# A change to a kernel

A Trainium2 kernel in raw Bass. Each change is traced through the code before it is run; then its result is given, and at the end why.

## The inputs

The reference program's inputs, by name, type and shape:

~~~text
x: float32 [2048, 128]
adj: float32 [2048, 2048]
L0_gnn_W_proj: float32 [128, 128]
L0_gnn_b_proj: float32 [128]
L0_gnn_W_gcn: float32 [128, 128]
L0_gnn_b_gcn: float32 [128]
L0_ffn_Wg: float32 [128, 8]
L0_ffn_bg: float32 [8]
L0_ffn_bias: float32 [8]
L0_ffn_W1: float32 [8, 128, 256]
L0_ffn_b1: float32 [8, 256]
L0_ffn_W2: float32 [8, 256, 128]
L0_ffn_b2: float32 [8, 128]
L1_gnn_w: float32 [128, 128]
L1_ffn_ln1_w: float32 [128]
L1_ffn_ln2_w: float32 [128]
L1_ffn_wq: float32 [128, 128]
L1_ffn_wk: float32 [64, 128]
L1_ffn_wv: float32 [64, 128]
L1_ffn_wo: float32 [128, 128]
L1_ffn_router_w: float32 [8, 128]
L1_ffn_w1: float32 [8, 341, 128]
L1_ffn_w2: float32 [8, 128, 341]
L1_ffn_w3: float32 [8, 341, 128]
~~~

## The kernel

This version passes the check below. Parts that the changes do not touch are left out, as marked.

~~~python
from contextlib import ExitStack
import concourse.bass as bass
from concourse import mybir
F32 = mybir.dt.float32
F16 = mybir.dt.float16
BF16 = mybir.dt.bfloat16
I32 = mybir.dt.int32
ALU = mybir.AluOpType
ACT = mybir.ActivationFunctionType
AX_X = mybir.AxisListType.X
P = 128
T = 2048
D = 128
NT = T // P
CW = 512
NC = T // CW
TPC = CW // P
# ... lines 18 to 29 left out
NKV = 2
HD = 32
SX = 32.0
SW = 256.0
SH = 8.0
SQ = 8.0
STAGE = 99
class Chain:
    def __init__(self, eng, sem):
        self.eng, self.sem, self.done, self.here = eng, sem, 0, 0
# ... lines 40 to 44 left out
    def turn(self, i, per):
# ... lines 46 to 55 left out
def program(nc, x_in, adj_t, adj_in, w_proj, b_proj, w_gcn, b_gcn, f0_wg, f0_bg, f0_bias, f0_w1, f0_b1,
            f0_w2, f0_b2, g1_w, ln1, ln2, wq, wk, wv, wo, w_router, f1_w1, f1_w2, f1_w3, cos_t, sin_t, out):
    with ExitStack() as ctx:
# ... lines 59 to 62 left out
        A = sb("A", [P, NT, T])
# ... lines 64 to 66 left out
        R = sb("R", [P, 5 * T])
        xT = sb("xT", [P, T])
        ident = sb("ident", [P, P])
# ... lines 70 to 73 left out
        wmat = sb("wmat", [P, 3, P])
# ... lines 75 to 79 left out
        bst = sb("bst", [P, NT, 6])
# ... lines 81 to 84 left out
        dis = sb("dis", [P, NT])
# ... lines 86 to 120 left out
        hagg = R[:, 0:2 * CW].rearrange("p (b t) -> p b t", b=2)
        zs = R[:, 2 * CW:4 * CW].rearrange("p (b t) -> p b t", b=2)
        ez = R[:, 4 * CW:6 * CW].rearrange("p (b t) -> p b t", b=2)
        frow = R[:, 6 * CW:8 * CW].rearrange("p (b t) -> p b t", b=2)
        cos_sb = R[:, 2 * T:3 * T]
        sin_sb = R[:, 3 * T:4 * T]
# ... lines 127 to 130 left out
        WQ, WQR, WK, WKR, WV, WR = 0, 128, 256, 320, 384, 448
        o += 456
        A16 = A[:, :, :].bitcast(F16)
        KQ = 3 * HD
        def slot(c, j, n=1):
            return A[:, j:j + n, CW * c:CW * c + CW]
# ... lines 137 to 142 left out
        def values(t, kv):
            o = CW * (t // TPC) + NKV * HD * (t % TPC) + HD * kv
            return A[:, 3, o:o + HD]
        def q16(c, part):
            return half(c, 4, part)
        def k16(c, part):
            return half(c, 5, part)[0:NKV * HD]
        rope = slot(0, 6, 6)
# ... lines 151 to 157 stand in the diff
        m16 = A[:, 15, o + 16:o + 24].bitcast(F16).rearrange("p (h q) -> p h q", h=NH)
        o = 4 * T + 848
        ident_b = R[:, o:o + 64].bitcast(BF16)
        ident_h = R[:, o + 64:o + 128].bitcast(F16)
        mask_ts = R[:, o + 128:o + 192].bitcast(BF16)
        mask_st = R[:, o + 192:o + 256].bitcast(BF16)
        v13 = A[:, 6:10, 2 * CW:2 * CW + H1].rearrange("p (s m) h -> p s m h", s=2)
        v2 = A[:, 10:12, 2 * CW:2 * CW + 3 * D].rearrange("p s (k d) -> p s k d", k=3)
# ... lines 166 to 179 left out
        th, tl = xT16[:, 0:T], xT16[:, T:2 * T]
        ps = ctx.enter_context(nc.psum_tensor("ps", [P, 8, CW], F32))
# ... lines 182 to 247 left out
        s_hagg = sem("gnn1_aggregate_copied")
        s_z = sem("gnn1_product")
        s_zn = sem("gnn1_negative_part")
        s_ez = sem("gnn1_exp_ready")
        s_x3 = sem("gnn1_added")
        s_attw = sem("attention_weights_loaded")
        s_attws = sem("attention_weights_split")
        s_hn = sem("attention_rows_ready")
        s_qp = sem("query_product")
        s_kp = sem("key_product")
        s_vp = sem("value_product")
        s_qr = sem("query_rotated")
        s_kr = sem("key_rotated")
        s_qhi = sem("query_high_ready")
        s_khi = sem("key_high_ready")
        s_V = sem("values_ready")
        s_qlo = sem("query_low_ready")
        s_klo = sem("key_low_ready")
        s_mc = sem("masks_made")
        s_stack = [sem(f"queries_keys_stacked_chunk{i}") for i in range(NC)]
        s_rm = sem("row_max_bank_filled")
        s_rmf = sem("row_max_bank_read")
# ... lines 270 to 280 left out
        s_thi = sem("layer1_high_ready")
# ... lines 282 to 298 left out
        def first_step(c, j):
            return j == TPC * c + TPC - 1
        def last_step(c, j):
            return j == (TPC * c - 1 if c else 0)
        def max_units(c):
            return [("max", t, h, b) for t in range(TPC * c, TPC * c + TPC) for h in range(NH) for b in range(c + 1)]
# ... lines 305 to 311 stand in the diff
        unit_no = {}
        for what in max_units(0) + neg_units(0):
            unit_no[what] = len(unit_no)
# ... lines 315 to 329 stand in the diff
                        unit_no[what] = len(unit_no)
        for name in ("out", "tr", "logit"):
            unit_no[(name, NC - 1)] = len(unit_no)
        TAIL_BANK = 7
        EARLY, LATE = slice(0, NT - TPC), slice(NT - TPC, NT)
# ... lines 335 to 341 stand in the diff
        small = [
            (wmat[:, 2, :], g1_w), (cols[:, 1:2], b_gcn), (cols[:, 2:3], ln1), (cols[:, 3:4], ln2),
            (wg32[:, :], f0_wg), (gbias[:, 0, :], f0_bg.partition_broadcast(P)),
            (gbias[:, 1, :], f0_bias.partition_broadcast(P)), (b2_sb[:, :], f0_b2),
# ... lines 346 to 349 left out
        def pick(chain, dve, n, L, lg):
# ... lines 351 to 358 left out
            if n == 0:
                chain(dve.scalar_tensor_tensor(out=lg[:, 5], in0=hot, scalar=NEG, in1=L, op0=ALU.mult, op1=ALU.add))
        def combine_weights(chain, eng, w1, w2, lg):
            bc = lambda v: v.unsqueeze(2).broadcast_to([P, NT, 8])
            chain(eng.tensor_tensor(lg[:, 6], lg[:, 3], bc(w1), ALU.mult))
# ... lines 364 to 366 left out
        def _(sp):
# ... lines 368 to 370 left out
            for j in range(NT):
                sp.dma_start(A[:, j, :], adj_t[j]).then_inc(s_A[j], 16)
# ... lines 373 to 392 left out
            if STAGE >= 3:
                sp.wait_ge(s_add0, E0 * NC + 2)
                for dst, src in ((cos_sb, cos_t), (sin_sb, sin_t)):
                    for h in range(NH):
                        sp.dma_start(dst[HD * h:HD * h + HD, :], src).then_inc(s_attw, 16)
                for dst, src in ((wq32, wq), (wk32, wk), (wv32, wv), (wo32, wo), (wr32, w_router)):
                    sp.dma_start(dst, src).then_inc(s_attw, 16)
# ... lines 400 to 406 left out
            if STAGE >= 4:
                for c in range(NC):
                    for done, src, dst, heads, order in ((s_qlo, q16, queries, NH, (0, 1, 0)), (s_klo, k16, keys, NKV, (0, 0, 1))):
                        sp.wait_ge(done, c + 1)
# ... lines 411 to 425 left out
            else:
# ... lines 427 to 430 left out
                else:
                    sp.wait_ge(s_x3, NC)
# ... lines 433 to 435 left out
        def _(pool):
# ... lines 437 to 455 left out
            for j in range(1, NT):
                pool.wait_ge(s_A[j], 16)
                pool.tensor_tensor(asum, A[:, 0, :] if j == 1 else asum, A[:, j, :], ALU.add).then_inc(s_asum, 1)
# ... lines 459 to 470 left out
            def split_expert0(s, count, free):
# ... lines 472 to 479 left out
                pool.tensor_tensor(w1l[:, s], st_w1[:, s], w1h[:, s], ALU.subtract).then_inc(s_w1s, 1)
                chain(times(flat0(w2h, s), flat0(st_w2, s), 1))
                pool.tensor_tensor(w2l[:, s], st_w2[:, s], w2h[:, s], ALU.subtract).then_inc(s_w2, 1)
# ... lines 483 to 490 left out
            pool.tensor_tensor(dis[:, :], sm[:, 11, :], neg_half[:, :], ALU.pow).then_inc(s_dis, 1)
# ... lines 492 to 501 left out
            pool.tensor_copy(ident_h[:, :], ident[:, :]).then_inc(s_mc, 1)
            pool.wait_ge(s_mc, 1)
            for g in range(NC):
# ... lines 505 to 507 left out
                pool.tensor_tensor(rd[:, w], rstd[:, w], dis[:, w], ALU.mult).then_inc(s_rstd, 1)
            if STAGE < 4:
                return
            for g in range(NC):
# ... lines 512 to 522 left out
                last.then_inc(s_mc, 1)
                pool.wait_ge(s_mc, g + 2)
            pool.memset(v2[:, :, 2, :], 0.0).then_inc(s_tail, 1)
            chain(pool.tensor_scalar(factor[:, 3:4], cols[:, 3:4], SW, None, ALU.mult))
            def split_expert1(s, count, free):
# ... lines 528 to 533 left out
                pool.tensor_tensor(v13l[:, s], v13[:, s], v13h[:, s], ALU.subtract).then_inc(s_w13, 1)
                chain(times(flat0(v2h, s), flat0(v2, s), 1))
                pool.tensor_tensor(v2l[:, s], v2[:, s], v2h[:, s], ALU.subtract).then_inc(s_w22, 1)
# ... lines 537 to 549 left out
        def _(act):
            for dst, src in first:
                act.dma_start(dst, src).then_inc(s_first, 16)
            for dst, src in small:
                act.dma_start(dst, src).then_inc(s_small, 16)
# ... lines 555 to 561 left out
            def features(done):
                for g in range(NC):
                    act.activation(xT[:, CW * g:CW * g + CW], ps[:, g, :], ACT.Relu, bias=cols[:, 1:2]).then_inc(done, 1)
# ... lines 565 to 567 left out
            with many_entries(act):
                with act.Fori(0, NT) as i:
                    act.wait_ge(g_sq, i + 1)
                    act.activation(f_row, f_row, ACT.Tanh).then_inc(g_tanh, 1)
                    for q in range(4):
                        act.wait_ge(g_tr, 4 * i + q + 1)
                        act.wait_ge(g_mm, 4 * i + q + 1)
                        act.activation(rT[:, q % 2, :], ps[:, 6 + q % 2, :], ACT.Copy).then_inc(g_cp, 1)
                act.wait_ge(g_mm, 4 * NT + 2)
                features(g_feat)
            def high_parts(n):
                g = n % NC
                act.wait_ge(s_tr, NC + n + 1)
                act.activation(xh[:, CW * g:CW * g + CW], ps[:, n % 2 + 6, :], ACT.Copy, scale=SX).then_inc(s_xhi, 1)
# ... lines 582 to 586 left out
            def relu(i, gg, k):
# ... lines 588 to 591 left out
                act.activation(h32[:, u % 4, :], ps[:, H_BANKS[u % 4], :], ACT.Relu, bias=b1[:, s, k:k + 1],
                               scale=1.0 / (SX * SW))
                act.activation(hh_hi[:, gg % 4, k, :], ps[:, H_BANKS[u % 4], :], ACT.Relu, bias=b1s[:, s, k:k + 1],
                               scale=SH / (SX * SW)).then_inc(s_relu, 1)
            def bias2_copy(half):
                act.wait_ge(s_cT, half + 1)
                act.activation(combT[:, 2 * CW * half:2 * CW * half + 2 * CW], ps[0:8, 4:6, :], ACT.Copy).then_inc(s_cTc, 1)
# ... lines 599 to 613 left out
            if STAGE < 3:
                return
            def aggregate_copy(c):
                act.wait_ge(s_agg1, c + 1)
                if c >= 2:
                    act.wait_ge(s_z, c - 1)
                act.activation(hagg[:, c % 2, :], ps[:, c % 2, :], ACT.Copy).then_inc(s_hagg, 1)
            def elu_exp(c):
                act.wait_ge(s_zn, c + 1)
                act.activation(ez[:, c % 2, :], ez[:, c % 2, :], ACT.Exp).then_inc(s_ez, 1)
            def high1(c):
                act.wait_ge(s_tr1, c + 1)
                act.activation(th[:, CW * c:CW * c + CW], ps[:, 3, :], ACT.Copy, scale=SX).then_inc(s_thi, 1)
            def high_queries(c):
                act.wait_ge(s_qr, c + 1)
                act.activation(q16(c, 0), rope[:, 2, :], ACT.Copy).then_inc(s_qhi, 1)
            def values_and_high_keys(c):
# ... lines 631 to 636 stand in the diff
                for c in range(NC):
                    aggregate_copy(c)
                    elu_exp(c)
# ... lines 640 to 656 stand in the diff
            def router_exp(n, w):
                act.wait_ge(s_route, n * ROUTE_STEPS + 2)
                act.activation(lg1[:, 2, w], lg1[:, 1, w], ACT.Exp).then_inc(s_re, 1)
            for n, (c, j) in enumerate(steps):
                t0 = max(0, P * (j - TPC * c))
                for pair in range(2):
                    act.wait_ge(s_st, 2 * n + pair + 1)
                    if n >= 2:
                        act.wait_ge(s_pv, n - 1)
                    act.activation(Pb[:, n % 2, 2 * pair:2 * pair + 2, t0:CW], ps[:, 2 * pair:2 * pair + 2, t0:CW], ACT.Exp,
                                   scale=1.0 / (SQ * SQ * float(HD) ** 0.5)).then_inc(s_p, 1)
# ... lines 668 to 673 stand in the diff
                    act.wait_ge(s_pv, n + 1)
                    act.activation(o_sb, ps[:, 6, :], ACT.Copy)
                    act.activation(d_sb, ps[:, 7, :], ACT.Copy).then_inc(s_od, 1)
            act.sem_inc(s_silu, 3)
            def silu(i, u):
# ... lines 679 to 682 left out
                act.activation(silu_sb[0:r, k, :], ps[0:r, k, :], ACT.Silu, scale=1.0 / (SX * SW)).then_inc(s_silu, 1)
            def high_hidden(i, u):
# ... lines 685 to 688 left out
                act.activation(g_hi(gg % 4, k)[0:r], g32[0:r, u % 6, :], ACT.Copy).then_inc(s_ghi, 1)
# ... lines 690 to 703 left out
        def _(pe):
# ... lines 705 to 713 left out
            for g in range(NC):
                pe.wait_ge(s_pre_ev, g + 1)
                pe.matmul(ps[:, 4 + g, :], wmat[:, 0, :], xT[:, CW * g:CW * g + CW], start=True, stop=True).then_inc(s_h2p, 1)
# ... lines 717 to 736 left out
            pe.transpose(ps[0:1, 6, 0:P], cnt[:, 0:1], ident[:, :]).then_inc(s_cmT, 1)
# ... lines 738 to 849 left out
            if STAGE < 3:
                return
            def aggregate(c):
                if c == 0:
                    pe.wait_ge(s_xn, 3 * NC)
                if c >= 2:
                    pe.wait_ge(s_hagg, c - 1)
                for j in range(NT):
                    if STAGE >= 4:
                        if c >= 2 and j == 0:
# ... lines 860 to 867 stand in the diff
                        q = j % TPC
                        pe.matmul(ps[:, c % 2, P * q:P * q + P], G[:, j, :], ident[:, :], start=(j == 0), stop=False,
                                  skip_group_check=True)
                    last = pe.matmul(ps[:, c % 2, :], G[:, j, :], A[:, j, CW * c:CW * c + CW],
                                     start=(j == 0 and c > 0), stop=(j == NT - 1), skip_group_check=True)
                last.then_inc(s_agg1, 1)
            def times_w(c):
                pe.wait_ge(s_hagg, c + 1)
                if c:
                    pe.wait_ge(s_x3, c)
                for q in range(TPC):
                    last = pe.matmul(ps[:, 2, P * q:P * q + P], hagg[:, c % 2, P * q:P * q + P], wmat[:, 2, :],
                                     start=True, stop=True)
                last.then_inc(s_z, 1)
            def transposed_rows(c):
                pe.wait_ge(s_hn, c + 1)
                if c:
                    pe.wait_ge(s_V, c)
                for q in range(TPC):
                    last = pe.transpose(ps[:, 3, P * q:P * q + P], frow[:, c % 2, P * q:P * q + P], ident[:, :])
                last.then_inc(s_tr1, 1)
            def product3(dst, w0, w1, g):
                for n, (b, a) in enumerate(((0, th), (0, tl), (1, th))):
                    last = pe.matmul(dst, watt[:, b, w0:w1], a[:, CW * g:CW * g + CW], start=(n == 0), stop=(n == 2))
                return last
            def query_products(c):
                if c == 0:
                    pe.wait_ge(s_attws, 1)
                else:
                    pe.wait_ge(s_kr, c)
# ... lines 898 to 918 stand in the diff
                    pe.wait_ge(s_rmf, n if bank == TAIL_BANK else n - 1)
                if what[0] == "max":
                    _, t, h, b = what
                    if (t % TPC, h, b) == (0, 0, 0):
# ... lines 923 to 928 stand in the diff
                    last = pe.matmul(ps[:, bank, 0:width], queries(t // TPC, h)[0:KQ, P * (t % TPC):P * (t % TPC) + P],
                                     keys(b, h // (NH // NKV))[0:KQ, 0:width], start=not diagonal, stop=True,
                                     skip_group_check=True)
                elif what[0] == "neg":
                    _, c, h = what
                    pe.wait_ge(s_m, c + 1)
                    for q in range(TPC):
                        last = pe.matmul(ps[KQ:KQ + 1, bank, P * q:P * q + P], m16[:, h, q:q + 1], ident_h[:, :],
                                         start=True, stop=True)
                elif what[0] == "out":
                    c = what[1]
                    pe.wait_ge(s_yT, c + 1)
                    for q in range(TPC):
                        last = pe.matmul(ps[:, bank, P * q:P * q + P], yT[:, c, P * q:P * q + P], wo32, start=True, stop=True)
                elif what[0] == "tr":
                    c = what[1]
# ... lines 945 to 950 stand in the diff
                    for q in range(TPC):
                        t = TPC * c + q
                        for m, (a, b) in enumerate(((th, 0), (tl, 0), (th, 1))):
# ... lines 954 to 959 stand in the diff
                k = j - TPC * c
# ... lines 961 to 966 stand in the diff
                    pe.matmul(ps[:, h, t0:t0 + P], ident_b[:, :], mask_st[:, :], start=True, stop=False,
                              skip_group_check=True)
                last = pe.matmul(ps[:, h, t0:CW], keys(j // TPC, h // (NH // NKV))[0:KQ + 1, P * (j % TPC):P * (j % TPC) + P],
                                 queries(c, h)[0:KQ + 1, t0:CW], start=k < 0, stop=True, skip_group_check=True)
                if h % 2:
                    last.then_inc(s_st, 1)
            def weigh(n, bank, heads):
# ... lines 974 to 979 stand in the diff
                    kv = h // (NH // NKV)
                    w = values(j, kv) if bank == 6 else ones[:, :]
                    last = pe.matmul(ps[HD * h:HD * h + HD, bank, t0:CW], w, Pb[:, n % 2, h, t0:CW],
# ... lines 983 to 1003 stand in the diff
                todo = [what for what in units_at[step] if filled_by_pe(what)]
                ends = last_step(*step) and n + 1 < len(steps)
                parts = [4, 5, 6, 7, 0, 1, 2, 3] if ends else list(range(8))
                among = 4 if ends else 8
                done = 0
                for turn, part in enumerate(parts):
                    upto = min(len(todo), -(-len(todo) * (turn + 1) // among))
                    for what in todo[done:upto]:
                        unit(what)
                    done = upto
                    if part >= NH:
                        weigh(n, 6 + (part - NH) // 2, (0, 1) if part % 2 == 0 else (2, 3))
                    elif n + 1 < len(steps):
# ... lines 1017 to 1044 left out
            pe.wait_ge(s_rmf, unit_no[("logit", NC - 2)] + 1)
# ... lines 1046 to 1052 left out
            pe.wait_ge(s_rmf, unit_no[("logit", NC - 1)] + 1)
# ... lines 1054 to 1063 left out
        def _(dve):
# ... lines 1065 to 1067 left out
            def statistics(g, src):
                for t in range(TPC * g, TPC * g + TPC):
                    last = dve.bn_stats(bst[:, t, :], src[:, t, :])
                chain(last)
                for t in range(TPC * g, TPC * g + TPC):
                    last = dve.bn_aggr(mv[:, t, :], bst[:, t, :])
                chain(last)
                dve.tensor_scalar(ve[:, TPC * g:TPC * g + TPC], mv[:, TPC * g:TPC * g + TPC, 1], EPS_LN, None,
                                  ALU.add).then_inc(s_var, 1)
# ... lines 1077 to 1148 left out
            for g in range(NC):
                dve.wait_ge(s_ftr, g + 1)
                dve.tensor_tensor(x[:, TPC * g:TPC * g + TPC, :].rearrange("p a d -> p (a d)"), ps[:, 6 + g % 2, :],
                                  x[:, TPC * g:TPC * g + TPC, :].rearrange("p a d -> p (a d)"), ALU.add).then_inc(s_x1, 1)
# ... lines 1153 to 1161 left out
            def low_parts(n):
                g = n % NC
                dve.wait_ge(s_xhi, n + 1)
                dve.scalar_tensor_tensor(out=xl[:, CW * g:CW * g + CW], in0=ps[:, n % 2 + 6, :], scalar=SX,
                                         in1=xh[:, CW * g:CW * g + CW], op0=ALU.mult, op1=ALU.subtract).then_inc(s_xlo, 1)
# ... lines 1167 to 1170 left out
            split(wg16[:, 0, :], wg16[:, 1, :], wg32[:, :], SW).then_inc(s_wg, 1)
# ... lines 1172 to 1176 left out
            split(w1h[:, 0], w1l[:, 0], st_w1[:, 0], SW).then_inc(s_w00, 1)
            split(w2h[:, 0], w2l[:, 0], st_w2[:, 0], SW).then_inc(s_w00, 1)
            dve.wait_ge(s_gate, 1)
            chain(dve.tensor_tensor(lg[:, 8, 0, :], gbias[:, 0, :], gbias[:, 1, :], ALU.add))
            dve.scalar_tensor_tensor(out=lg[:, 0], in0=ps[:, 4, 0:8 * NT].rearrange("p (t e) -> p t e", e=8),
                                     scalar=1.0 / (SX * SW), in1=lg[:, 8, 0, :].unsqueeze(1).broadcast_to([P, NT, 8]),
                                     op0=ALU.mult, op1=ALU.add).then_inc(s_logit, 1)
# ... lines 1184 to 1188 left out
            def low(i, gg):
                for k in range(K0):
# ... lines 1191 to 1193 left out
                    dve.scalar_tensor_tensor(out=hh_lo[:, gg % 4, k, :], in0=h32[:, u % 4, :], scalar=SH,
                                             in1=hh_hi[:, gg % 4, k, :], op0=ALU.mult, op1=ALU.subtract).then_inc(s_hlo, 1)
# ... lines 1196 to 1200 left out
            def add(i, gg):
# ... lines 1202 to 1214 left out
            def turn(i, first, last):
                for gg in range(2 * NC):
                    low(i, gg)
                    if first and gg == 0:
                        pick(chain, dve, 1, lg[:, 5], lg)
                        dve.tensor_tensor(sm[:, 2], sm[:, 1], sm[:, 0], ALU.subtract).then_inc(s_diff, 1)
                    if first and gg == 1:
# ... lines 1222 to 1228 left out
                        dve.tensor_scalar(sm[:, 11, :], ps[:, 5, 0:NT], 1.0, None, ALU.add).then_inc(s_degv, 1)
# ... lines 1230 to 1235 left out
                    if first and gg in (6, 7):
# ... lines 1237 to 1240 left out
                        dve.tensor_tensor(x[:, w, :].rearrange("p t d -> p (t d)"), ps[:, 4:6, :].rearrange("p c t -> p (c t)"),
                                          x[:, w, :].rearrange("p t d -> p (t d)"), ALU.add).then_inc(s_b2a, 1)
# ... lines 1243 to 1249 left out
            turn(E0 // 2 - 1, False, True)
            for gg in (2 * NC - 2, 2 * NC - 1):
                add(E0 // 2 - 1, gg)
                statistics_of_gnn1(gg - NC)
            if STAGE < 3:
                return
            for g in range(NC):
                dve.wait_ge(s_rstd, 2 * NC + g + 1)
                for t in range(TPC * g, TPC * g + TPC):
                    last = dve.tensor_scalar(G[:, t, :], x[:, t, :], mv[:, t, 0:1], rd[:, t:t + 1], ALU.subtract, ALU.mult)
                last.then_inc(s_xn, 1)
            if STAGE >= 4:
                dve.wait_ge(s_attw, 16 * (2 * NH + 5))
                for src, ln, a, b in ((wq32, 2, WQ, WQR), (wk32, 2, WK, WKR), (wv32, 2, WV, WR), (wr32, 3, WR, WR + 8)):
                    chain(dve.tensor_scalar(src, src, cols[:, ln:ln + 1], SW, ALU.mult, ALU.mult))
                    chain(split(watt[:, 0, a:b], watt[:, 1, a:b], src, 1.0))
                for part in range(2):
                    for a, b, n in ((WQ, WQR, NH), (WK, WKR, NKV)):
                        w = HD * n
                        src = watt[:, part, a:a + w].rearrange("p (h s d) -> p h s d", h=n, s=2)
                        dst = watt[:, part, b:b + w].rearrange("p (h s d) -> p h s d", h=n, s=2)
# ... lines 1271 to 1283 stand in the diff
                dve.scalar_tensor_tensor(out=rows(x, c), in0=ez[:, c % 2, :], scalar=-1.0, in1=rows(x, c), op0=ALU.add,
                                         op1=ALU.add).then_inc(s_x3, 1)
            if STAGE < 4:
                for c in range(NC):
                    elu(c)
            if STAGE < 4:
                return
            def elu_and_statistics(c):
                elu(c)
                dve.wait_ge(s_x3, c + 1)
                statistics(c, x)
            def layer1_rows(c):
                normalise(3 * NC + c + 1, c, x, xn)
                if c >= 2:
                    dve.wait_ge(s_tr1, c - 1)
                for q in range(TPC):
                    t = TPC * c + q
                    last = dve.tensor_scalar(frow[:, c % 2, P * q:P * q + P], x[:, t, :], mv[:, t, 0:1], rd[:, t:t + 1],
                                             ALU.subtract, ALU.mult)
                last.then_inc(s_hn, 1)
            def low1(c):
                dve.wait_ge(s_thi, c + 1)
                dve.scalar_tensor_tensor(out=tl[:, CW * c:CW * c + CW], in0=ps[:, 3, :], scalar=SX,
                                         in1=th[:, CW * c:CW * c + CW], op0=ALU.mult, op1=ALU.subtract).then_inc(s_tlo, 1)
            def rotate(c, parts, b0, ready, done, high_done, low_done, dst):
                dve.wait_ge(ready, c + 1)
                for n, table in enumerate((cos_sb, sin_sb)):
                    last = dve.scalar_tensor_tensor(out=rope[0:parts, b0 + n, :], in0=ps[0:parts, 6 + n, :],
                                                    scalar=SQ / (SX * SW), in1=table[0:parts, CW * c:CW * c + CW],
                                                    op0=ALU.mult, op1=ALU.mult)
                chain(last)
                dve.tensor_tensor(rope[0:parts, b0 + 2, :], rope[0:parts, b0, :], rope[0:parts, b0 + 1, :],
                                  ALU.add).then_inc(done, 1)
                dve.wait_ge(high_done, c + 1)
                dve.tensor_tensor(dst(c, 1), rope[0:parts, b0 + 2, :], dst(c, 0), ALU.subtract).then_inc(low_done, 1)
                dve.wait_ge(low_done, c + 1)
            def rotate_queries(c):
# ... lines 1321 to 1334 stand in the diff
                at = n * ROUTE_STEPS + step
                logits, exps, eq, key = lg1[:, 0, w], lg1[:, 2, w], lg1[:, 1, w], lg1[:, 8, w]
                hot = (lg1[:, 3, w], lg1[:, 4, w])
                rest = lg1[:, 5, w]
# ... lines 1339 to 1342 left out
                if step == 0:
                    dve.wait_ge(s_rmf, unit_no[("logit", (w.stop - 1) // TPC)] + 1)
                    i = dve.reduce_max(a, logits, AX_X)
                elif step == 1:
                    i = dve.tensor_tensor(eq, logits, bc(a), ALU.subtract)
                elif step == 2:
                    dve.wait_ge(s_re, n + 1)
                    i = dve.reduce_sum(a, exps, AX_X)
                elif step == 3:
                    i = dve.reciprocal(b, a)
                elif step == 4:
                    i = dve.tensor_tensor(logits, exps, bc(b), ALU.mult)
                elif step in (5, 11):
# ... lines 1356 to 1377 left out
            def unit(what):
                if filled_by_pe(what):
                    n, bank = unit_no[what], unit_bank(what)
                    dve.wait_ge(s_rm, n + 1)
                if what[0] == "max":
                    _, t, h, b = what
                    width = P * (t % TPC + 1) if b == t // TPC else CW
                    dve.reduce_max(pm[:, h, t % TPC, b:b + 1], ps[:, bank, 0:width], AX_X).then_inc(s_rmf, 1)
                    c = t // TPC
                    if what == max_units(c)[-1]:
                        dve.wait_ge(s_rmf, n + 1)
# ... lines 1389 to 1391 left out
                elif what[0] == "neg":
                    _, c, h = what
                    dve.tensor_copy(queries(c, h)[KQ:KQ + 1], ps[KQ:KQ + 1, bank, :]).then_inc(s_rmf, 1)
                elif what[0] == "out":
                    c = what[1]
                    w = slice(TPC * c, TPC * c + TPC)
                    dve.tensor_tensor(rows(xn, c), ps[:, bank, :], rows(xn, c), ALU.add).then_inc(s_rmf, 1)
                    dve.wait_ge(s_rmf, n + 1)
# ... lines 1400 to 1406 left out
                    dve.scalar_tensor_tensor(out=ve[:, w], in0=ve[:, w], scalar=EPS_RMS, in1=mv[:, w, 1], op0=ALU.add,
                                             op1=ALU.add).then_inc(s_ms, 1)
                elif what[0] == "rows":
# ... lines 1410 to 1413 left out
                    last.then_inc(s_fn, 1)
                    dve.tensor_tensor(rows(x, c), rows(x, c), rows(xn, c), ALU.add).then_inc(s_x4, 1)
                elif what[0] == "tr":
                    c = what[1]
# ... lines 1418 to 1423 stand in the diff
                                      1.0 / (SX * SW), None, ALU.mult).then_inc(s_rmf, 1)
                elif what == ("choose", 0):
                    for step in (0, 1):
                        route(step, EARLY, 0)
                elif what == ("choose", 2):
                    for step in range(2, ROUTE_STEPS):
                        route(step, EARLY, 0)
            def normalised(c, part):
                w = slice(P * part, P * part + P)
                if part < TPC:
                    if part == 0:
                        dve.wait_ge(s_od, c + 1)
                    dve.reciprocal(r_sb[:, w], d_sb[:, w]).then_inc(s_rec, 1)
                else:
# ... lines 1438 to 1455 stand in the diff
                    while part <= TPC and what[0] == "out":
                        normalised(c - 1, part)
                        part += 1
                    unit(what)
# ... lines 1460 to 1469 left out
            def hidden(i, u):
# ... lines 1471 to 1475 left out
                dve.scalar_tensor_tensor(out=g32[0:r, u % 6, :], in0=ps[0:r, 3 + k, :], scalar=SH / (SX * SW),
                                         in1=silu_sb[0:r, k, :], op0=ALU.mult, op1=ALU.mult).then_inc(s_hh, 1)
            def low_hidden(i, u):
# ... lines 1479 to 1481 left out
                dve.tensor_tensor(g_lo(gg % 4, k)[0:r], g32[0:r, u % 6, :], g_hi(gg % 4, k)[0:r],
                                  ALU.subtract).then_inc(s_glo, 1)
# ... lines 1484 to 1559 left out
~~~

## The check

Each version is built for the chip and then run in the instruction-level simulator with its race detector on. The run must end, and the outputs must be finite and agree with the reference within bounds. A version can fail by a data race, a semaphore race, a deadlock, NaN or inf, wrong values, a read of memory that it has not written, or a refusal by the build. The simulator fills memory that was never written with NaN and refuses most reads of bytes that still belong to an earlier tile. The race detector takes semaphore waits and drains, with what follows from them, as order. Queue order serves between TensorE's matmuls and transposes, except in the row-tile case below; on another engine it does not order a compute instruction's write after an earlier compute instruction's read, whatever the distance. It also counts as data races, when nothing orders them, two engines on one PSUM bank and 32-partition quadrant, reads included; two matmuls from different row tiles of one tiling mode into one bank and quadrant; and two Pool instructions in which different Q7 cores both read or both write the same 16 partitions, the cores being counted from each operand's start partition. A wait on an engine's compute instruction covers its earlier compute instructions. Most reads of SBUF or PSUM bytes last written under another tensor's name are refused, padding included.

## Change 1, to the kernel above

~~~diff
--- before.py
+++ after.py
@@ -151,7 +151,7 @@
         yT = slot(1, 6, 4)
         o_sb, d_sb, r_sb = (A[:, j, CW:2 * CW] for j in (10, 11, 12))
         Pb = slot(3, 6, 8).rearrange("p (b h) t -> p b h t", b=2)
-        o = 3 * CW
+        o = 0
         pm = A[:, 15, o:o + NH * TPC * NC].rearrange("p (h q b) -> p h q b", h=NH, q=TPC)
         o += NH * TPC * NC
         m32 = A[:, 15, o:o + 16].rearrange("p (h q) -> p h q", h=NH)
@@ -305,7 +305,15 @@
         def neg_units(c):
             return [("neg", c, h) for h in range(NH)]
         def filled_by_pe(what):
-            return what[0] in ("max", "neg", "out", "tr", "logit")
+            return what[0] in ("max", "neg", "out", "tr", "logit", "w", "t", "qa", "qb", "ka", "kb", "v")
+        before = {(0, 0): [("w", 3)],
+                  (0, 1): [("v", 2), ("qa", 2), ("qb", 2), ("qsum", 2)],
+                  (0, 2): [("qlow", 2), ("ka", 2), ("kb", 2), ("ksum", 2)],
+                  (0, 3): [("klow", 2)],
+                  (1, 0): [("qa", 3), ("qb", 3), ("qsum", 3)],
+                  (1, 1): [("qlow", 3), ("ka", 3), ("kb", 3), ("ksum", 3)],
+                  (1, 2): [("klow", 3), ("v", 3)]}
+        behind = {(0, 0): [("elu", 3), ("t", 2)], (0, 1): [("stat", 3)], (0, 2): [("rows1", 3)], (0, 3): [("t", 3)]}
         after = {2: ("out",), 3: ("rows",), 4: ("tr",), 6: ("logit",)}
         choose = {8: ("choose", 0), 9: ("choose", 1), 10: ("choose", 2)}
         units_at = {}
@@ -315,15 +323,17 @@
         for c in range(NC):
             own = [step for step in steps if step[0] == c]
             todo = max_units(c + 1) if c + 1 < NC else []
-            per_step = -(-len(todo) // (len(own) - 1))
+            late = 1 if c == 1 else 0
+            per_step = -(-len(todo) // (len(own) - 1 - late))
             for turn, step in enumerate(own):
-                units = todo[turn * per_step:(turn + 1) * per_step]
+                units = todo[(turn - late) * per_step:(turn + 1 - late) * per_step] if turn >= late else []
                 if turn == len(own) - 1 and todo:
                     units = neg_units(c + 1)
                 if c and turn in after:
                     units = units + [after[turn] + (c - 1,)]
                 if c == NC - 1 and turn in choose:
                     units = units + [choose[turn]]
+                units = before.get((c, turn), []) + units + behind.get((c, turn), [])
                 units_at[step] = units
                 for what in units:
                     if filled_by_pe(what):
@@ -335,7 +345,6 @@
         def unit_bank(what):
             return TAIL_BANK if what[0] in ("out", "tr", "logit") and what[1] == NC - 1 else 4 + unit_no[what] % 2
         H_BANKS = (0, 1, 6, 7)
-        EARLY_UNITS = 8
         ROUTE_STEPS = 23
         block = ctx.enter_context(nc.Block())
         first = [(wmat[:, 0, :], w_proj), (wmat[:, 1, :], w_gcn), (cols[:, 0:1], b_proj)]
@@ -631,6 +640,8 @@
                 act.wait_ge(s_vp, c + 1)
                 act.activation(A[:, 3, CW * c:CW * c + TPC * NKV * HD], ps[:, 3, 0:TPC * NKV * HD],
                                ACT.Copy, scale=1.0 / (SX * SW)).then_inc(s_V, 1)
+                high_keys(c)
+            def high_keys(c):
                 act.wait_ge(s_kr, c + 1)
                 act.activation(k16(c, 0), rope[0:NKV * HD, 5, :], ACT.Copy).then_inc(s_khi, 1)
             if STAGE < 4:
@@ -640,17 +651,18 @@
             if STAGE < 4:
                 return
             aggregate_copy(0)
-            for c in range(1, NC + 1):
-                if c >= 2:
-                    high_queries(c - 2)
-                elu_exp(c - 1)
-                if c >= 2:
-                    values_and_high_keys(c - 2)
-                high1(c - 1)
-                if c < NC:
-                    aggregate_copy(c)
-            high_queries(NC - 1)
-            values_and_high_keys(NC - 1)
+            elu_exp(0)
+            high1(0)
+            aggregate_copy(1)
+            high_queries(0)
+            elu_exp(1)
+            values_and_high_keys(0)
+            high1(1)
+            aggregate_copy(2)
+            high_queries(1)
+            elu_exp(2)
+            values_and_high_keys(1)
+            aggregate_copy(3)
             def high_of_rows(c):
                 act.wait_ge(s_rm, unit_no[("tr", c)] + 1)
                 act.activation(th[:, CW * c:CW * c + CW], ps[:, unit_bank(("tr", c)), :], ACT.Copy, scale=SX).then_inc(s_thi, 1)
@@ -668,6 +680,16 @@
                 for what in units_at[(c, j)]:
                     if what[0] == "tr":
                         high_of_rows(what[1])
+                    if what[0] == "t":
+                        act.wait_ge(s_rm, unit_no[what] + 1)
+                        act.activation(th[:, CW * what[1]:CW * what[1] + CW], ps[:, unit_bank(what), :], ACT.Copy,
+                                       scale=SX).then_inc(s_thi, 1)
+                    if what[0] == "elu":
+                        elu_exp(what[1])
+                    if what[0] == "qsum":
+                        high_queries(what[1])
+                    if what[0] == "ksum":
+                        high_keys(what[1])
                     if what == ("choose", 1):
                         router_exp(0, EARLY)
                 if last_step(c, j):
@@ -860,8 +882,11 @@
                             query_products(c - 2)
                         if c >= 2 and j == 4:
                             key_value_products(c - 2)
-                        if c >= 1 and j == 13:
+                        if c in (1, 2) and j == 13:
                             transposed_rows(c - 1)
+                        if c == NC - 1 and j >= 6:
+                            for what in early[2 * (j - 6):2 * (j - 5)]:
+                                unit(what)
                     if c >= 1 and j == 2:
                         times_w(c - 1)
                     if j // TPC == c:
@@ -898,21 +923,21 @@
                 pe.wait_ge(s_tlo, c + 1)
                 product3(ps[:, 6, :], WQ, WQR, c)
                 product3(ps[:, 7, :], WQR, WK, c).then_inc(s_qp, 1)
-            def key_value_products(c):
+            def value_products(bank, c):
                 for q in range(TPC):
                     t = TPC * c + q
                     for n, (a, b) in enumerate(((th, 0), (tl, 0), (th, 1))):
-                        last = pe.matmul(ps[:, 3, NKV * HD * q:NKV * HD * (q + 1)], a[:, P * t:P * t + P],
+                        last = pe.matmul(bank[:, NKV * HD * q:NKV * HD * (q + 1)], a[:, P * t:P * t + P],
                                          watt[:, b, WV:WR], start=(n == 0), stop=(n == 2))
-                last.then_inc(s_vp, 1)
+                return last
+            COLUMNS = {"qa": (WQ, WQR), "qb": (WQR, WK), "ka": (WK, WKR), "kb": (WKR, WV)}
+            def key_value_products(c):
+                value_products(ps[:, 3, :], c).then_inc(s_vp, 1)
                 pe.wait_ge(s_qr, c + 1)
                 product3(ps[0:NKV * HD, 6, :], WK, WKR, c)
                 product3(ps[0:NKV * HD, 7, :], WKR, WV, c).then_inc(s_kp, 1)
-            for c in range(NC):
-                aggregate(c)
-            if STAGE < 4:
-                times_w(NC - 1)
-                return
+            early = max_units(0) + neg_units(0)
+            assert len(early) == 20
             def unit(what):
                 n, bank = unit_no[what], unit_bank(what)
                 if n >= 2:
@@ -923,6 +948,7 @@
                         pe.wait_ge(s_stack[t // TPC], 16 * 3 * (NH + NKV))
                     diagonal = b == t // TPC
                     width = P * (t % TPC + 1) if diagonal else CW
+                    pe.wait_ge(s_mc, 1)
                     if diagonal:
                         pe.matmul(ps[:, bank, width - P:width], ident_b[:, :], mask_ts[:, :], start=True, stop=False,
                                   skip_group_check=True)
@@ -945,6 +971,26 @@
                     pe.wait_ge(s_fn, c + 1)
                     for q in range(TPC):
                         last = pe.transpose(ps[:, bank, P * q:P * q + P], G[:, TPC * c + q, :], ident[:, :])
+                elif what[0] == "w":
+                    c = what[1]
+                    pe.wait_ge(s_hagg, c + 1)
+                    for q in range(TPC):
+                        last = pe.matmul(ps[:, bank, P * q:P * q + P], hagg[:, c % 2, P * q:P * q + P], wmat[:, 2, :],
+                                         start=True, stop=True)
+                elif what[0] == "t":
+                    c = what[1]
+                    pe.wait_ge(s_hn, c + 1)
+                    for q in range(TPC):
+                        last = pe.transpose(ps[:, bank, P * q:P * q + P], frow[:, c % 2, P * q:P * q + P], ident[:, :])
+                elif what[0] in COLUMNS:
+                    c = what[1]
+                    pe.wait_ge(s_rmf, unit_no[("t", c)] + 1)
+                    w0, w1 = COLUMNS[what[0]]
+                    last = product3(ps[0:w1 - w0, bank, :], w0, w1, c)
+                elif what[0] == "v":
+                    c = what[1]
+                    pe.wait_ge(s_rmf, unit_no[("t", c)] + 1)
+                    last = value_products(ps[:, bank, :], c)
                 else:
                     c = what[1]
                     pe.wait_ge(s_rmf, unit_no[("tr", c)] + 1)
@@ -954,6 +1000,11 @@
                             last = pe.matmul(ps[:, bank, 8 * q:8 * q + 8], a[:, P * t:P * t + P], watt[:, b, WR:WR + 8],
                                              start=(m == 0), stop=(m == 2))
                 last.then_inc(s_rm, 1)
+            for c in range(NC):
+                aggregate(c)
+            if STAGE < 4:
+                times_w(NC - 1)
+                return
             def scores(n, h):
                 pair = h // 2
                 c, j = steps[n]
@@ -961,6 +1012,7 @@
                 t0 = max(0, P * k)
                 if first_step(c, j):
                     pe.wait_ge(s_rmf, unit_no[("neg", c, NH - 1)] + 1)
+                    pe.wait_ge(s_mc, c + 2)
                 if n and h % 2 == 0:
                     pe.wait_ge(s_p, 2 * (n - 1) + pair + 1)
                 if k >= 0:
@@ -974,6 +1026,8 @@
                 c, j = steps[n]
                 t0 = max(0, P * (j - TPC * c))
                 pe.wait_ge(s_p, 2 * n + 2)
+                if first_step(c, j) and c >= 2:
+                    pe.wait_ge(s_rmf, unit_no[("v", c)] + 1)
                 if first_step(c, j) and c:
                     pe.wait_ge(s_od, c)
                 for h in heads:
@@ -983,21 +1037,11 @@
                                      start=first_step(c, j), stop=last_step(c, j), skip_group_check=True)
                 if bank == 7 and h == NH - 1:
                     last.then_inc(s_pv, 1)
-            pe.wait_ge(s_mc, 1)
-            early = max_units(0) + neg_units(0)
-            query_products(NC - 2)
-            times_w(NC - 1)
-            for what in early[0:EARLY_UNITS]:
-                unit(what)
-            key_value_products(NC - 2)
-            transposed_rows(NC - 1)
-            for what in early[EARLY_UNITS:]:
-                unit(what)
-            query_products(NC - 1)
-            key_value_products(NC - 1)
-            pe.wait_ge(s_kr, NC)
-            pe.wait_ge(s_V, NC)
-            pe.wait_ge(s_mc, NC + 1)
+            pe.wait_ge(s_hagg, NC)
+            pe.wait_ge(s_x3, NC - 1)
+            pe.wait_ge(s_V, 2)
+            pe.wait_ge(s_kr, 2)
+            pe.wait_ge(s_mc, 3)
             for h in range(NH):
                 scores(0, h)
             for n, step in enumerate(steps):
@@ -1271,13 +1315,16 @@
                         dve.tensor_scalar(dst[:, :, 0, :], src[:, :, 1, :], -1.0, None, ALU.mult)
                         last = dve.tensor_copy(dst[:, :, 1, :], src[:, :, 0, :])
                 last.then_inc(s_attws, 1)
-            def elu(c):
-                dve.wait_ge(s_z, c + 1)
+            def scaled_product(c, bank):
                 for q in range(TPC):
                     t = TPC * c + q
-                    last = dve.tensor_scalar(zs[:, c % 2, P * q:P * q + P], ps[:, 2, P * q:P * q + P], dis[:, t:t + 1],
+                    last = dve.tensor_scalar(zs[:, c % 2, P * q:P * q + P], ps[:, bank, P * q:P * q + P], dis[:, t:t + 1],
                                              None, ALU.mult)
-                chain(last)
+                return last
+            def elu(c, scaled=False):
+                if not scaled:
+                    dve.wait_ge(s_z, c + 1)
+                    chain(scaled_product(c, 2))
                 dve.tensor_scalar(ez[:, c % 2, :], zs[:, c % 2, :], 0.0, None, ALU.min).then_inc(s_zn, 1)
                 chain(dve.scalar_tensor_tensor(out=rows(x, c), in0=zs[:, c % 2, :], scalar=0.0, in1=rows(x, c), op0=ALU.max, op1=ALU.add))
                 dve.wait_ge(s_ez, c + 1)
@@ -1321,14 +1368,6 @@
                 rotate(c, P, 0, s_qp, s_qr, s_qhi, s_qlo, q16)
             def rotate_keys(c):
                 rotate(c, NKV * HD, 3, s_kp, s_kr, s_khi, s_klo, k16)
-            for c in range(NC - 1):
-                if c:
-                    rotate_queries(c - 1)
-                elu_and_statistics(c)
-                if c:
-                    rotate_keys(c - 1)
-                layer1_rows(c)
-                low1(c)
             def route(step, w, n):
                 W = w.stop - w.start
                 bc = lambda v: v.unsqueeze(2).broadcast_to([P, W, 8])
@@ -1418,6 +1457,45 @@
                     dve.wait_ge(s_thi, NC + c + 1)
                     dve.scalar_tensor_tensor(out=tl[:, CW * c:CW * c + CW], in0=ps[:, bank, :], scalar=SX,
                                              in1=th[:, CW * c:CW * c + CW], op0=ALU.mult, op1=ALU.subtract).then_inc(s_rmf, 1)
+                elif what[0] == "w":
+                    scaled_product(what[1], bank).then_inc(s_rmf, 1)
+                    dve.wait_ge(s_rmf, n + 1)
+                elif what[0] == "elu":
+                    elu(what[1], scaled=True)
+                elif what[0] == "stat":
+                    dve.wait_ge(s_x3, what[1] + 1)
+                    statistics(what[1], x)
+                elif what[0] == "rows1":
+                    layer1_rows(what[1])
+                elif what[0] == "t":
+                    c = what[1]
+                    dve.wait_ge(s_thi, c + 1)
+                    dve.scalar_tensor_tensor(out=tl[:, CW * c:CW * c + CW], in0=ps[:, bank, :], scalar=SX,
+                                             in1=th[:, CW * c:CW * c + CW], op0=ALU.mult, op1=ALU.subtract).then_inc(s_rmf, 1)
+                elif what[0] in ("qa", "qb", "ka", "kb"):
+                    c = what[1]
+                    parts, b0 = (P, 0) if what[0][0] == "q" else (NKV * HD, 3)
+                    swapped = what[0][1] == "b"
+                    table = sin_sb if swapped else cos_sb
+                    dve.scalar_tensor_tensor(out=rope[0:parts, b0 + swapped, :], in0=ps[0:parts, bank, :],
+                                             scalar=SQ / (SX * SW), in1=table[0:parts, CW * c:CW * c + CW],
+                                             op0=ALU.mult, op1=ALU.mult).then_inc(s_rmf, 1)
+                elif what[0] in ("qsum", "ksum"):
+                    parts, b0, done = (P, 0, s_qr) if what[0][0] == "q" else (NKV * HD, 3, s_kr)
+                    dve.wait_ge(s_rmf, unit_no[(what[0][0] + "b", what[1])] + 1)
+                    dve.tensor_tensor(rope[0:parts, b0 + 2, :], rope[0:parts, b0, :], rope[0:parts, b0 + 1, :],
+                                      ALU.add).then_inc(done, 1)
+                elif what[0] in ("qlow", "klow"):
+                    c = what[1]
+                    parts, b0, high_done, low_done, dst = ((P, 0, s_qhi, s_qlo, q16) if what[0][0] == "q" else
+                                                           (NKV * HD, 3, s_khi, s_klo, k16))
+                    dve.wait_ge(high_done, c + 1)
+                    dve.tensor_tensor(dst(c, 1), rope[0:parts, b0 + 2, :], dst(c, 0), ALU.subtract).then_inc(low_done, 1)
+                    dve.wait_ge(low_done, c + 1)
+                elif what[0] == "v":
+                    c = what[1]
+                    dve.tensor_scalar(A[:, 3, CW * c:CW * c + TPC * NKV * HD], ps[:, bank, 0:TPC * NKV * HD],
+                                      1.0 / (SX * SW), None, ALU.mult).then_inc(s_rmf, 1)
                 elif what[0] == "logit":
                     c = what[1]
                     dve.tensor_scalar(lg1[:, 0, TPC * c:TPC * c + TPC], ps[:, bank, 0:8 * TPC].rearrange("p (t e) -> p t e", e=8),
@@ -1438,18 +1516,20 @@
                     dve.wait_ge(s_rec, TPC * (c + 1))
                     dve.tensor_tensor(yT[:, c, :], o_sb, r_sb, ALU.mult).then_inc(s_yT, 1)
                     dve.wait_ge(s_yT, c + 1)
-            early = max_units(0) + neg_units(0)
-            rotate_queries(NC - 2)
-            elu_and_statistics(NC - 1)
-            for what in early[0:EARLY_UNITS]:
+            elu_and_statistics(0)
+            layer1_rows(0)
+            low1(0)
+            rotate_queries(0)
+            elu_and_statistics(1)
+            rotate_keys(0)
+            layer1_rows(1)
+            low1(1)
+            rotate_queries(1)
+            elu_and_statistics(2)
+            rotate_keys(1)
+            for what in max_units(0) + neg_units(0):
                 unit(what)
-            rotate_keys(NC - 2)
-            layer1_rows(NC - 1)
-            low1(NC - 1)
-            for what in early[EARLY_UNITS:]:
-                unit(what)
-            rotate_queries(NC - 1)
-            rotate_keys(NC - 1)
+            layer1_rows(2)
             part = TPC + 1
             for n, (c, j) in enumerate(steps):
                 for what in units_at[(c, j)]:
~~~

### Trace

1. Hunks in order.
- `o = 0` moves `pm`, `m32`, `m16` to `A[:, 15, 0:88]`.
- The unit lists gain w, t, q, k and v units in `before` and `behind`. `late` shifts the max units in c=1, and `EARLY_UNITS` goes.
- ACT gets a split `high_keys`, an unrolled order and new per-step work.
- PE runs the 20 early units inside `aggregate(3)`. Further new PE units use banks 4 and 5, and the gates before `scores(0)` change.
- DVE gets `scaled_product`, new unit bodies and a new prologue order.

2. `pm` storage. `pm` takes 4*4*4 = 64 columns, `m32` 64:80 and `m16` 80:88, all in chunk 0 of row 15. Does an aggregation still read there? `aggregate(3)` reads `A[:, j, 1536:2048]`. Only `aggregate(0)` reads 0:512, and the first `pm` write waits for `s_rm` from a PE instruction after it. The old place would now overlap the matmul for j=15 in `aggregate(3)`. `rope` is rows 6 to 11. The definitions of `queries` and `keys` and lines 166 to 179 are left out, so no other tenant of row 15 can be excluded or shown.

3. `pm` reuse. Chunk 1 maxima follow the chunk 0 neg units on DVE. Each neg unit waits `s_rm`, and PE waited `s_m` before producing it. The reduction that reads `pm` is therefore complete.

4. Early units. j=6 takes early[0:2], j=10 takes [8:10] and j=15 takes [18:20]. There are 16 max and 4 neg units, so all 20 are issued. They use banks 4 and 5, while the aggregation is in bank 1 and the q and k products are in 6 and 7. `start=True` clears bits only in its own bank, by the Trainium skill on PSUM. The open group in bank 1 is intact.

5. Can `aggregate(3)` deadlock with ACT?
- ACT's `aggregate_copy(3)` waits `s_agg1` 4, so nothing the early units need may come after it.
- DVE before the units needs `s_z` 3 (PE j=2), `s_ez` 3 (`elu_exp(2)`), `s_kp` 2 (PE j=4) and `s_khi` 2 (`values_and_high_keys(1)`). Both ACT items precede `aggregate_copy(3)`.
- Chunk 0 stacking needs `s_qlo` 1 and `s_klo` 1, which come earlier still.

6. Middle trip, c=2. PE runs query_products(0), times_w(1), key_value_products(0), transposed_rows(1). DVE runs rotate_queries(0), elu(1), rotate_keys(0), layer1_rows(1), low1(1). ACT runs high_queries(0), elu_exp(1), values/keys(0), high1(1). The three orders agree. In c=3, query_products(1) waits `s_kr` 1 and `s_tlo` 2, and `low1(1)` precedes `rotate_queries(1)`.

7. Gates before `scores(0)`, which writes banks 0 to 3. `s_hagg` 4 frees banks 0 and 1. `s_x3` 3 frees bank 2 after `elu(2)`. Bank 3 was last read by the value copy of chunk 1, which `s_V` 2 covers. `s_kr` 2 frees 6 and 7. Removed counts of 4 for `s_V` and `s_kr` concern work that now goes through banks 4 and 5.

8. `s_mc` 3 instead of 5. Statistics of chunk 3 now come in step (0,1), so a Pool loop needing them before `s_mc` 3 would hang. Lines 512 to 522 are left out. The printed increment is once per g, and 3 needs g=0 and 1 only. `scores` adds `pe.wait_ge(s_mc, c + 2)`, which gives 2, 3, 4, 5. Chunk 3 then needs 5, long after `stat` 3. The earlier loop, lines 504 to 508, multiplies by `dis`, which suits the rows of `G` (`s_rstd` 2*NC+g+1). It does not visibly need the new statistics.

9. Masks. Max units wait `s_mc` 1 from the `ident_h` copy, and the wait covers earlier Pool instructions. Neg units use `ident_h` later on the same PE queue.

10. Step (0,0) is w3, 11 max(1), elu3, t2.
- PE: w3 waits `s_hagg` 4, and t2 waits `s_hn` 3 from `layer1_rows(2)` before the loop.
- DVE: w3 writes zs slot 1, whose old reader `elu(1)` was waited through `s_x3`. It then waits its own `s_rmf`. `elu(3)` gives `s_zn` 4 and waits `s_ez` 4.
- ACT: after the two exps it does elu_exp(3) and then the t2 copy, in the DVE order. The exps need `s_st` 1 and 2, already issued. No cycle.

11. Bank reuse for units. PE waits `s_rmf` >= n-1, so the reader of n-2 is done. Each new filled unit increments `s_rmf` once. For t, ACT reads the bank too, but DVE waits `s_thi` before its own read and increment. Two engines never hold the bank together.

12. Steps (0,1) to (0,3).
- v2 and qa2 wait for DVE's t2.
- qsum2 waits qb2, which covers qa2. ACT high_queries(2) gives `s_qhi` 3 and qlow2 in (0,2) waits it.
- klow2 in (0,3) waits `s_khi` 3 from ksum2 in (0,2).
- t3 waits `s_hn` 4 from rows1 3, and `stat` 3 precedes that by a step.
- frow slot 1 is guarded by `s_tr1` 2, which is reached in c=2.

13. Rope overwrite. qa3 in (1,0) writes rope 0, read by qsum2. qlow2 waited `s_qhi`, which follows `s_qr`, so that read is complete. rope 2 is freed by the `low_done` wait. Keys use 3 to 5 alike.

14. Unit counts. c=0: ceil(32/3)=11, giving 11, 11, 10, then neg. c=1: ceil(48/6)=8 over turns 1 to 6, neg in turn 7. c=2: ceil(64/11)=6. The first chunk 2 max unit is in (1,1), after klow2 in (0,3). The first chunk 3 one is in (2,0), after klow3 in (1,2). Each stack is therefore reachable.

15. Later counts. tr0 in (1,4) waits `s_thi` 5: two prologue copies, t2, t3, then its own. Values of chunks 2 and 3 are waited in `weigh` at the first step for c>=2. v3 in (1,2) precedes them. Shapes: ka and kb are 64 columns into 64 partitions, qa and qb 128.

16. Removed totals. `s_z`, `s_tr1`, `s_V` and `s_tlo` no longer all reach 4. No printed STAGE 4 line waits for 4 on them, and left-out lines cannot be judged. DVE, ACT and PE use PSUM only in legal forms, fp32.

17. Forecast. The riskiest access is the early `pm` write during `aggregate(3)`, closed by its column range 0:88 and the `s_rm` wait. The riskiest wait is `s_mc` 3, whose producer is partly unseen but matches the count. No fault is established, so a pass is expected.

Verdict before the run: it passes the check (chance of passing: 77 in 100).

### Result

The version passed the check.

## Why change 1 passed

A near version produced NaN or inf:

~~~text
NonfiniteError: bst has 16 nonfinite elements, 2.083333333333333%
~~~

From that version to this one:

~~~diff
--- before.py
+++ after.py
@@ -152,5 +152,5 @@
         o_sb, d_sb, r_sb = (A[:, j, CW:2 * CW] for j in (10, 11, 12))
         Pb = slot(3, 6, 8).rearrange("p (b h) t -> p b h t", b=2)
-        o = 3 * CW
+        o = 0
         pm = A[:, 15, o:o + NH * TPC * NC].rearrange("p (h q b) -> p h q b", h=NH, q=TPC)
         o += NH * TPC * NC
~~~

The easiest place to break is column storage in `A[:, 15, ...]`. The early units now run inside `aggregate(3)` from j=6, before its last matmul, which reads `A[:, 15, 1536:2048]`. With `o = 3 * CW`, `pm`, `m32` and `m16` occupy columns 1536 to 1623 of that row. The neg units come at j=14 and j=15, ahead of the j=15 matmul, and PE waits there with `pe.wait_ge(s_m, c + 1)`. By then DVE has written the maxima over adjacency entries. The semaphores order write and read, so the damage is in the data and no race is needed.

`o = 0` moves the 88 columns to chunk 0. In this layer only `aggregate(0)` reads them, and it is over by then.

The near version differs in that line alone. Its message counts 16 of 768 elements, and 768 is one `bn_stats` output of 128 by 6. Likely the fp16 pairs of `m16` (columns 1616 to 1623), read as fp32, gave huge finite values in the rows of tile 12 on partitions 80 to 87, and two of the six statistics of each of these 8 rows overflowed, which makes 16. The message names neither tile nor partitions.

In the earlier kernel these units ran after `aggregate(c)` had finished for every chunk, so column 1536 was safe there. The deciding rule comes from the code: bytes must not be reused before their last read.

The trace in hindsight. The forecast was right. Step 2 decided it: "The old place would now overlap the matmul for j=15 in `aggregate(3)`", which is the near version's fault, and step 4's slices place all 20 units before that matmul. Steps 2, 8 and 16 rested partly on left-out lines: other tenants of row 15, the Pool loop behind `s_mc`, and unseen waits for 4. The pass settles that none of them fails in the simulator; nothing was run on a chip.

To carry over. When work is moved ahead of the last read of a large input, check whether its scratch lies in bytes of that input that the remaining reads still need. Semaphores that order the overwrite before the read do not protect the values.
